# A change to a kernel

A Trainium2 kernel in raw Bass. Each change is traced through the code before it is run; then its result is given, and at the end why.

## The inputs

From the reference program:

~~~python
kernel_name = 'mk_flamingo_gated_d2_seqx_r8_46c3a9'
~~~

The reference program's inputs, by name, type and shape:

~~~text
x: float32 [16, 128, 256]
ctx_2048: float32 [16, 128, 256]
mask_Bx1x2048_fk1: float32 [16, 1, 256]
g_xattn: float32 [2]
g_ffn: float32 [2]
L0_xattn_Wq: float32 [128, 128]
L0_xattn_bq: float32 [128]
L0_xattn_Wk: float32 [128, 128]
L0_xattn_bk: float32 [128]
L0_xattn_Wv: float32 [128, 128]
L0_xattn_bv: float32 [128]
L0_ffn_gate_w: float32 [1024, 256]
L0_ffn_gate_b: float32 [1024]
L0_ffn_val_w: float32 [1024, 256]
L0_ffn_val_b: float32 [1024]
L0_ffn_out_w: float32 [256, 1024]
L0_ffn_out_b: float32 [256]
L1_xattn_q_w: float32 [256, 2048]
L1_xattn_q_b: float32 [2048]
L1_xattn_k_w: float32 [256, 2048]
L1_xattn_k_b: float32 [2048]
L1_xattn_v_w: float32 [256, 2048]
L1_xattn_v_b: float32 [2048]
L1_xattn_ki_w: float32 [256, 2048]
L1_xattn_ki_b: float32 [2048]
L1_xattn_vi_w: float32 [256, 2048]
L1_xattn_vi_b: float32 [2048]
L1_xattn_o_w: float32 [2048, 256]
L1_xattn_o_b: float32 [256]
L1_xattn_nq_s: float32 [2048]
L1_xattn_nkt_s: float32 [2048]
L1_xattn_nki_s: float32 [2048]
L1_ffn_positions: int32 [2, 128]
L1_ffn_ln1_w: float32 [256]
L1_ffn_ln2_w: float32 [256]
L1_ffn_q_w: float32 [3072, 256]
L1_ffn_kv_w: float32 [4160, 256]
L1_ffn_o_w: float32 [256, 2048]
L1_ffn_gate_w: float32 [16, 256]
L1_ffn_w1: float32 [16, 352, 256]
L1_ffn_w2: float32 [16, 256, 176]
L1_ffn_sh_gu_w: float32 [704, 256]
L1_ffn_sh_down_w: float32 [256, 352]
~~~

## The kernel

This version passes the check below. Parts that the changes do not touch are left out, as marked.

~~~python
import numpy as np
from contextlib import ExitStack
import concourse.bass as bass
from concourse import mybir
from concourse.bass import ds
F32 = mybir.dt.float32
F32R = mybir.dt.float32r
BF16 = mybir.dt.bfloat16
ALU = mybir.AluOpType
ACT = mybir.ActivationFunctionType
AX = mybir.AxisListType
P = 128
BATCHES, TOKENS, DIM = 16, 128, 256
# ... lines 14 to 20 left out
ROUND = 12582912.0
class Scope:
# ... lines 23 to 29 left out
    def sb(self, name, shape, dt=F32):
        return self.stack.enter_context(self.nc.sbuf_tensor(f"{self.tag}_{name}", shape, dt))
    def ps(self, name, shape, dt=F32):
        return self.stack.enter_context(self.nc.psum_tensor(f"{self.tag}_{name}", shape, dt))
    def sem(self, name):
        self.sems.append(self.nc.alloc_semaphore(f"{self.tag}_{name}"))
        return self.sems[-1]
def after(eng, sem, value):
    if not (isinstance(value, int) and value <= 0):
        eng.wait_ge(sem, value)
# ... lines 40 to 51 left out
    x = stack.enter_context(nc.sbuf_tensor("x_sb", [P, BATCHES, DIM], F32))
    ident = stack.enter_context(nc.sbuf_tensor("ident", [P, P], F32))
# ... lines 54 to 89 left out
def attend_channels(nc, res, io, gate, work):
    x_sb, ident = res["x"], res["ident"]
    with ExitStack() as stack:
# ... lines 93 to 106 left out
        tg = s.sb("tg", [P, 1])
# ... lines 108 to 134 left out
        add = s.sb("add", [P, DIM])
# ... lines 136 to 141 left out
        ld_x, ld_c, ld_m = ([s.sem(f"{n}{k}") for k in range(2)] for n in ("ld_x", "ld_c", "ld_m"))
# ... lines 143 to 147 left out
        nbias_ready, xn_ready = s.sem("nbias_ready"), s.sem("xn_ready")
# ... lines 149 to 158 left out
        sent = [s.sem(f"sent{p}") for p in range(2)]
# ... lines 160 to 213 left out
        with nc.Block() as block:
# ... lines 215 to 236 left out
                def gather(b):
                    p, i = b % 2, b // 2
                    sp.wait_ge(out_copied, 2 * b + 2)
                    if b >= 2:
                        sp.wait_ge(moved[p], 32 * i)
                    for r in range(A_SLOTS):
                        a = A_ROWS * r
                        for part in range(2):
                            sp.dma_start(heads[p, part].rearrange("(r j d) t -> r d j t", r=A_SLOTS, j=A_TILES)[r],
                                         osb[a + A_HD * part:a + A_HD * part + A_HD, p, :, :])\
                              .then_inc(sent[p], 16)
                    sp.wait_ge(sent[p], 128 * (i + 1))
                    after(sp, x_done, 3 * (b - 1))
                    sp.dma_start(num[:, p, :], heads[p, 0]).then_inc(moved[p], 16)
                    sp.dma_start(den[:, p, :], heads[p, 1]).then_inc(moved[p], 16)
# ... lines 252 to 402 left out
            def _(pe):
# ... lines 404 to 465 left out
                def weigh(b, j):
# ... lines 467 to 472 left out
                    for t in range(2):
                        for v in range(A_SLOTS):
                            r = (v + 2) % A_SLOTS
                            mm = pe.matmul(out[A_ROWS * r:A_ROWS * r + A_ROWS, j % 2, :],
                                           vT[:, b % A_BUFS, t, A_TILES * r + j, :],
                                           prob[:, (U * b + A_SLOTS * j + v) % PR, t, :], start=(t == 0), stop=(t == 1),
                                           skip_group_check=True)
# ... lines 480 to 563 left out
def bit_linear_ffn(nc, res, gate_w, val_w, out_w, bias, bias_part, out_b, gate, blank_rows, work):
    x_sb, ident = res["x"], res["ident"]
    HID = 4 * DIM
# ... lines 567 to 570 left out
    with ExitStack() as stack:
        s = Scope(nc, stack, "b")
        raw = s.sb("raw", [P, 3, KT * HID])
# ... lines 574 to 584 left out
        tg = s.sb("tg", [P, 1])
# ... lines 586 to 623 left out
        xT_ps = s.ps("xT", [P, KT, P], BF16)
# ... lines 625 to 628 left out
        consts_ready, tanh_ready, obt_ready, warm_done = (s.sem(n) for n in ("consts", "tanh", "obt_r", "warm_d"))
        rows_blank, xr_own = s.sem("rows_blank"), s.sem("xr_own")
        ln_own, var_ready, rstd_ready, xn_ready = (s.sem(n) for n in ("ln_own", "var_r", "rstd_r", "xn_r"))
# ... lines 632 to 637 left out
        xr_ready, xq_ready, xT_psum, xT_ready = (s.sem(n) for n in ("xr_r", "xq_r", "xT_psum", "xT_r"))
# ... lines 639 to 650 left out
        with nc.Block() as block:
            @block.sync
            def _(sp):
# ... lines 654 to 657 left out
                sp.dma_start(g[:, :], gate.broadcast_to([P, 1])).then_inc(ld_b, 16)
                sp.dma_start(obb[:, :], out_b.broadcast_to([P, DIM])).then_inc(ld_b, 16)
# ... lines 660 to 663 left out
                                     sT[k][lo * (b - a):lo * (b - a) + b - a, :]).then_inc(ld_s, 16)
                sp.wait_ge(gram_psum, 4)
# ... lines 666 to 673 stand in the diff
                  .then_inc(filled, 16)
            @block.gpsimd
            def _(pool):
                pool.memset(half[:, :], -0.5).then_inc(consts_ready, 1)
                pool.memset(ones[:, :], 1.0).then_inc(consts_ready, 1)
                pool.memset(back[:, :], ROUND).then_inc(consts_ready, 1)
                pool.tensor_copy(identb[:, :], ident[:, :]).then_inc(consts_ready, 1)
# ... lines 681 to 706 left out
            def _(act):
# ... lines 708 to 742 left out
                def silu(n, c):
# ... lines 744 to 1058 left out
GB = 4
GROUPS = BATCHES // GB
QUADS = HEADS // 4
GT = GB * TOKENS
UNITS = GROUPS * 4
def prepare_tokens(nc, x_sb, ident, xn, xTh, xTl, eps, weight=None, centre=False, fetch=None, saved=None):
# ... lines 1065 to 1071 left out
        wb = s.sb("wb", [P, DIM])
        turned = [s.ps(f"turned{k}", [P, KT, 2, P]) for k in range(4)]
        ld, consts, own = s.sem("ld"), s.sem("consts"), s.sem("own")
        var_ready, rstd_ready, xn_ready = s.sem("var_ready"), s.sem("rstd_ready"), s.sem("xn_ready")
        turned_psum, hi_ready, lo_ready = s.sem("turned_psum"), s.sem("hi_ready"), s.sem("lo_ready")
        PAIRS = BATCHES // 2
# ... lines 1078 to 1160 left out
        raw, rkb = work.turned_context(), work.key_rows()
# ... lines 1162 to 1173 left out
        tg = s.sb("tg", [P, 1])
# ... lines 1175 to 1177 left out
        ld_c, ld_b = loads
        consts, own = s.sem("consts"), s.sem("own")
        var_ready, rstd_ready, nbias_ready, xn_ready = (s.sem(n) for n in ("var_ready", "rstd_ready", "nbias_ready",
                                                                           "xn_ready"))
        turned_psum, hi_ready, lo_ready = s.sem("turned_psum"), s.sem("hi_ready"), s.sem("lo_ready")
# ... lines 1183 to 1422 left out
def attend_tokens(nc, tag, x_sb, ident, q_parts, kv_parts, first, cols, gate, rowmul, rqs, nrqs, spare=None):
    normed = cols is not None
    QC = 4 * HD
    with ExitStack() as stack:
# ... lines 1427 to 1453 left out
            tg = s.sb("tg", [P, 1])
# ... lines 1455 to 1486 left out
        with nc.Block() as block:
# ... lines 1488 to 1492 left out
                def load(i):
                    if not isinstance(i, int):
                        sp.wait_ge(wqk_lo, i * 4)
                        first.load_qk(sp, i)
                        sp.wait_ge(wo_lo, i * 4)
                        first.load_v(sp, i)
                    sp.wait_ge(wv_lo, i + 1)
                    sp.dma_start(raw_vo[:, :].rearrange("p (h c) -> p h c", h=4), first.w[3][:, ds(i * 4, 4), :])\
                      .then_inc(ld_o, 16)
# ... lines 1502 to 1710 left out
            def _(dve):
# ... lines 1712 to 1718 left out
                def scale_k(i, h):
# ... lines 1720 to 1722 left out
                    for n in range(2):
                        for kt in range(KT):
                            ins = dve.tensor_tensor(raw_qk[:, 1, kt, c], raw_qk[:, 1, kt, c], knorm[:, n, c], ALU.mult)
# ... lines 1726 to 1730 left out
                def split_qk(i, h):
                    dve.wait_ge(wqk_hi, i * 4 + h + 1)
                    c = slice(HD * h, HD * h + HD)
                    for kt in range(KT):
                        ins = dve.tensor_tensor(wqkv_l[:, 0:2, kt, c], raw_qk[:, :, kt, c],
# ... lines 1736 to 1763 left out
                def shift(t, k):
                    g_, p = k // 4, k % 2
# ... lines 1766 to 1778 left out
                def rest_oT(t, k):
                    dve.wait_ge(oT_hi, t + 1)
                    o, i_, hi = oT_l[:, k % 2, :, :], oT_ps[:, :, :], oT_h[:, k % 2, :, :].bitcast(F32)
                    if normed:
                        ins = dve.scalar_tensor_tensor(o, i_, bv[:, k % 4:k % 4 + 1], hi, ALU.add, ALU.subtract)
                    else:
                        ins = dve.tensor_tensor(o, i_, hi, ALU.subtract)
                    ins.then_inc(oT_lo, 1)
                def add_group(i, k):
                    g_ = ((k - 3) // 4) % 4
# ... lines 1789 to 1829 left out
def text_free_attention(nc, res, work, ctx_in, w, cols, key_norm, out_b, gate):
    x_sb, ident = res["x"], res["ident"]
    with ExitStack() as stack:
# ... lines 1833 to 1839 left out
        first = QuadWeights(nc, stack, "cw", w, key_norm)
        with ExitStack() as inner:
# ... lines 1842 to 1846 left out
            loads = ld_c, ld_b = i.sem("ld_c"), i.sem("ld_b")
            def fetch(sp):
                sp.dma_start(ctx_sb[:, :, 0:DIM], ctx_in.rearrange("b p n -> p b n")).then_inc(ld_c, 16)
                sp.dma_start(ob[:, :], out_b.broadcast_to([P, DIM])).then_inc(ld_b, 16)
                sp.dma_start(g[:, :], gate.broadcast_to([P, 1])).then_inc(ld_b, 16)
                first.fetch(sp)
            prepare_text_free(nc, work, x_sb, ident, xn, ctx_sb, xTh, xTl, cTh, cTl, rqs, nrqs, ob, g, loads, fetch)
        attend_tokens(nc, "ca", x_sb, ident, (xTh, xTl), (cTh, cTl), first, cols, gate, work.key_rows(), rqs, nrqs,
                      work.weights[1][:, :, :].rearrange("p h c -> p (h c)"))
EXPERTS, EXPERT_HID, SHARED_HID, TOPK = 16, 176, 352, 4
# ... lines 1857 to 1864 stand in the diff
EARLY = 5
RAW_BUFS = 5
IN_FLIGHT = 3
SH_TILES, SH_ROWS = 3, 118
TABLE = 80
PLANE = BATCHES * TOKENS
PLANES = 2
Y_BUFS = 4
class ExpertWeights:
    def __init__(self, nc, stack, w, w2):
        s = Scope(nc, stack, "mw")
        self.w, self.w2 = w, w2
        self.down = s.sb("down", [HALF_HID, EXPERTS * D_COLS])
        self.raw = s.sb("raw", [P, RAW_BUFS, W_COLS])
# ... lines 1879 to 1889 stand in the diff
           .then_inc(self.w_hi, 1)
    def split_lo(self, dve, big, e):
        c = 2 * W_COLS * e
        dve.wait_ge(self.w_hi, e + 1)
        dve.tensor_tensor(big[:, c + W_COLS:c + 2 * W_COLS], self.raw[:, e % RAW_BUFS, :],
# ... lines 1895 to 1900 stand in the diff
    spare = [EARLY * 2 * W_COLS]
    def borrow(count):
        spare[0] += count
        return big[:, spare[0] - count:spare[0]]
    xTh, xTl = (borrow(KT * toks).rearrange("p (k t) -> p k t", k=KT) for _ in range(2))
    hid_h, hid_l = (borrow(2 * GT).rearrange("p (a t) -> p a t", a=2) for _ in range(2))
    gu_hf, gu_lf = (borrow(2 * KT * SHARED_HID) for _ in range(2))
    d_hf, d_lf = (borrow(SH_TILES * DIM)[0:SH_ROWS, :] for _ in range(2))
    gu_h, gu_l = (a.rearrange("p (n k c) -> p n k c", n=2, k=KT) for a in (gu_hf, gu_lf))
# ... lines 1910 to 1917 stand in the diff
        raw_gu = s.sb("raw_gu", [P, 2 * KT * SHARED_HID])
        raw_d = s.sb("raw_d", [SH_ROWS, SH_TILES * DIM])
        stats = s.sb("stats", [P, BATCHES, 6])
        mv = s.sb("mv", [P, BATCHES, 2])
# ... lines 1922 to 1928 stand in the diff
        sh = s.sb("sh", [P, BATCHES, EXPERTS])
        e = s.sb("e", [P, BATCHES, PAD])
        top = s.sb("top", [P, BATCHES, 8])
# ... lines 1932 to 1940 left out
        ends = s.sb("ends", [P, EXPERTS])
# ... lines 1942 to 1948 stand in the diff
        hid = s.sb("hid", [P, 2, GT])
        turned = [s.ps(f"turned{k}", [P, KT, 2, P]) for k in range(4)]
        flat = [a[:, :, :, :].rearrange("p k b t -> p (k b t)") for a in turned]
        g_ps, u_ps = flat[0:2], flat[2:4]
        l_ps = s.ps("l", [P, BATCHES, 2, EXPERTS])
# ... lines 1954 to 1959 stand in the diff
        xn_ready, turned_psum, x_hi, x_lo = s.sem("xn_ready"), s.sem("turned_psum"), s.sem("x_hi"), s.sem("x_lo")
# ... lines 1961 to 1972 stand in the diff
            @block.sync
# ... lines 1974 to 1987 stand in the diff
            @block.gpsimd
            def _(pool):
# ... lines 1990 to 1993 left out
                pool.memset(passed[:, :, EXPERTS:EXPERTS + 1], 0.0).then_inc(consts_set, 1)
# ... lines 1995 to 2016 stand in the diff
                    pe.wait_ge(xn_ready, 2 * m + 2)
# ... lines 2018 to 2021 left out
                    mm.then_inc(turned_psum, 1)
# ... lines 2023 to 2034 left out
                def tally():
# ... lines 2036 to 2040 left out
                    mm.then_inc(n_psum, 1)
                    pe.matmul(c_ps[:, 0:BATCHES, :], tri[:, :], chosen[:, :, :], start=True, stop=False,
                              skip_group_check=True)
                    for b in range(BATCHES - 1):
                        left = BATCHES - 1 - b
                        mm = pe.matmul(c_ps[:, b + 1:BATCHES, :], ones[:, :],
# ... lines 2047 to 2052 stand in the diff
                    if t == 0:
                        pe.wait_ge(sh_lo, 2)
                    for n, ps, free, done in ((0, g_ps, silu_ready, g_psum), (1, u_ps, hid_ready, u_psum)):
# ... lines 2056 to 2062 left out
                def down(t):
# ... lines 2064 to 2068 left out
                    for b in range(GB):
                        ah, al = (a[r, p, P * b:P * b + P] for a in (hid_h, hid_l))
                        pe.matmul(acc[:, b, :], ah, d_h[r, j, :], start=(j == 0 and b % 2 == 0), stop=False,
                                  skip_group_check=True)
                        pe.matmul(acc[:, b, :], ah, d_l[r, j, :], start=False, stop=False, skip_group_check=True)
                        mm = pe.matmul(acc[:, b, :], al, d_h[r, j, :], start=False, stop=(j == SH_TILES - 1),
                                       skip_group_check=True)
# ... lines 2076 to 2081 left out
                for t in range(UNITS_S + 2):
                    if t < UNITS_S:
# ... lines 2084 to 2089 stand in the diff
            def _(act):
                def gates(t):
                    r = slice(0, width(t % SH_TILES))
                    act.wait_ge(g_psum, t + 1)
                    after(act, hid_ready, t - 1)
                    act.activation(silu[r, t % 2, :], g_ps[t % 2][r, :], ACT.Silu).then_inc(silu_ready, 1)
                def round_hid(t):
                    r = slice(0, width(t % SH_TILES))
# ... lines 2098 to 2103 stand in the diff
                    act.wait_ge(turned_psum, m + 1)
                    act.activation(xTh[:, :, 2 * P * m:2 * P * m + 2 * P],
                                   turned[m % 4][:, :, :, :].rearrange("p k b t -> p k (b t)"), ACT.Copy).then_inc(x_hi, 1)
                act.wait_ge(ld_s, 32)
                act.activation(gu_hf, raw_gu[:, :], ACT.Copy).then_inc(sh_hi, 1)
                act.activation(d_hf, raw_d[:, :], ACT.Copy).then_inc(sh_hi, 1)
                act.wait_ge(ld_c, 32)
# ... lines 2111 to 2114 left out
                act.activation(first.tg[:, :], g[:, :], ACT.Tanh).then_inc(tanh_ready, 1)
                for n in range(EARLY):
                    first.split_hi(act, big, n)
                for t in range(UNITS_S):
# ... lines 2119 to 2124 stand in the diff
                    first.split_hi(act, big, n)
            @block.vector
            def _(dve):
                links = [0]
                def chained(ins):
                    links[0] += 1
                    ins.then_inc(own, 1)
                    dve.wait_ge(own, links[0])
# ... lines 2133 to 2140 left out
                def hidden(t):
# ... lines 2142 to 2145 left out
                    dve.tensor_tensor(hid[r, p, :], silu[r, p, :], u_ps[p][r, :], ALU.mult).then_inc(hid_ready, 1)
                def rest_hid(t):
                    p, r = t % 2, slice(0, width(t % SH_TILES))
                    dve.wait_ge(hid_hi, t + 1)
                    dve.tensor_tensor(hid_l[r, p, :], hid[r, p, :], hid_h[r, p, :].bitcast(F32), ALU.subtract)\
                       .then_inc(hid_lo, 1)
                def add_group(g_):
# ... lines 2153 to 2160 stand in the diff
                                          times.unsqueeze(2).broadcast_to([P, TABLE, EXPERTS - 1]), ALU.is_le)\
                           .then_inc(table_own, 1)
                    if k == 1:
                        dve.wait_ge(table_own, 1)
                        dve.tensor_tensor(first.pick[:, :, :], passed[:, :, 0:EXPERTS], passed[:, :, 1:EXPERTS + 1],
                                          ALU.subtract).then_inc(table_own, 1)
                    if k == 2:
                        dve.tensor_reduce(owner[:, :], passed[0:1, :, 1:EXPERTS], AX.X, ALU.add).then_inc(table_own, 1)
                        dve.wait_ge(table_own, 3)
                        dve.tensor_scalar(first.etab[0:1, 0, :], owner[:, :], float(2 * W_COLS), None, ALU.mult)\
                           .then_inc(table_own, 1)
                        dve.tensor_scalar(first.etab[0:1, 1, :], owner[:, :], float(D_COLS), None, ALU.mult)\
                           .then_inc(table_own, 1)
# ... lines 2174 to 2233 left out
                dve.wait_ge(c_psum, 1)
                chained(dve.tensor_tensor(place[:, :, :], c_ps[:, 0:BATCHES, :],
                                          base[:, :].unsqueeze(1).broadcast_to([P, BATCHES, EXPERTS]), ALU.add))
                chained(dve.tensor_tensor(place[:, :, :], place[:, :, :], chosen[:, :, :], ALU.mult))
# ... lines 2238 to 2255 stand in the diff
                    first.split_lo(dve, big, n)
# ... lines 2257 to 2289 stand in the diff
        BATCH_LOAD = 16
        KEEP = (24, 34, 44, 54)
        at_gu, at_d = {}, {}
        def all_sent(eng):
            for k in range(Y_BUFS):
# ... lines 2295 to 2318 stand in the diff
                    load_plane(sp, n, 0)
                for n in range(GROUPS):
                    b = slice(GB * n, GB * n + GB)
                    sp.wait_ge(added, PLANES * (n + 1))
                    sp.dma_start(out[b].rearrange("b p n -> p b n"), x_sb[:, b, :]).then_inc(stored, 16)
                sp.wait_ge(stored, 16 * GROUPS)
            @block.gpsimd
# ... lines 2326 to 2338 stand in the diff
                    act.wait_ge(gu_psum, t + 1)
                    after(act, hid_ready, t - 1)
                    act.activation(silu[:, t % 2, :], gu_ps[t % 2][:, 0:EXPERT_HID], ACT.Silu).then_inc(silu_ready, 1)
                def copy_y(t):
                    act.wait_ge(y_psum, t + 1)
                    after(act, sent[t % Y_BUFS], 16 * (t // Y_BUFS))
                    act.activation(ysb[:, t % Y_BUFS, :], y_ps[t % 2][:, 0:DIM], ACT.Copy).then_inc(y_copied, 1)
# ... lines 2346 to 2366 left out
            def _(pe):
                def turn_x(t):
                    pe.wait_ge(x_in[t % X_BUFS], 16 * (t // X_BUFS + 1))
                    after(pe, x_lo, t - 1)
                    for k in range(KT):
                        mm = pe.transpose(xT_ps[t % 2][:, k, :], xg[:, t % X_BUFS, P * k:P * k + P], ident[:, :])
                    mm.then_inc(xT_psum, 1)
                def gates_and_values(t):
                    if t % BATCH_LOAD == 0:
                        n = min(BATCH_LOAD, NT - t)
                        for row, table, top in ((0, at_gu, 2 * W_COLS), (1, at_d, D_COLS)):
                            _, got = nc.values_load_multi_w_load_instructions(
                                first.etab[0:1, row, t:t + n], engines=(mybir.EngineType.PE,), min_val=0,
# ... lines 2380 to 2409 left out
                for i in range(-2, NT + 2):
# ... lines 2411 to 2414 left out
                    if 0 <= i - 1 < NT:
                        turn_h(i - 1)
                    if 0 <= i + 2 < NT:
# ... lines 2418 to 2444 stand in the diff
                    dve.wait_ge(x_hi, t + 1)
                    dve.tensor_tensor(xl[:, t % 2, :, :], xT_ps[t % 2][:, 0:KT, :], xh[:, t % 2, :, :].bitcast(F32),
                                      ALU.subtract).then_inc(x_lo, 1)
# ... lines 2448 to 2466 stand in the diff
                for n in range(GROUPS):
                    b = slice(GB * n, GB * n + GB)
# ... lines 2469 to 2475 stand in the diff
    scale = float(QHD) ** -0.5
    with ExitStack() as inner:
# ... lines 2478 to 2485 left out
        with nc.Block() as block:
# ... lines 2487 to 2490 left out
            def _(pool):
# ... lines 2492 to 2495 left out
                pool.affine_select(out=causal[:, :, :], in_=causal[:, :, :], compare_op=ALU.is_ge,
                                   fill=-1.0e9 / scale, base=0, pattern=[[0, GB], [-1, TOKENS]],
                                   channel_multiplier=1).then_inc(blank, 1)
        quads = QuadWeights(nc, inner, "dw", w, None)
        with nc.sbuf_tensor("d_xn1", [P, BATCHES, DIM], F32) as xn:
# ... lines 2501 to 2503 left out
    with ExitStack() as middle:
        m = Scope(nc, middle, "w")
        big = m.sb("all", [P, EXPERTS * 2 * W_COLS], F32R)
        first = ExpertWeights(nc, middle, expert_w, expert_d)
        sort_and_share(nc, x_sb, ident, first, big, ln2, gate_w, gu_w, down_w, consts, gate, slots, filled)
        routed_experts(nc, x_sb, ident, first, big, before, slots, results, out)
def gated_layers(nc, io, out):
    with ExitStack() as stack:
# ... lines 2512 to 2518 stand in the diff
            attend_channels(nc, res, io, io["g_xattn"][0:1, 0:1], work)
            bit_linear_ffn(nc, res, io["b_gate_w"], io["b_val_w"], io["b_out_w"], io["b_bias"], io["b_bias_part"],
                           io["b_out_b"], io["g_ffn"][0:1, 0:1], (slots, results, io["d_fill"], filled), work)
# ... lines 2522 to 2526 left out
def lay_out(inputs):
# ... lines 2528 to 2542 left out
    rows = np.zeros((4, 2, A_TILES * A_SLOTS, A_ROWS), np.float32)
# ... lines 2544 to 2590 left out
    down = np.zeros((SH_TILES * SH_ROWS, DIM), sd.dtype)
    down[:SHARED_HID] = sd.T
# ... lines 2593 to 2604 stand in the diff
    from concourse.bass_utils import run_bass_kernel_spmd
    nc = bacc.Bacc("TRN2", target_bir_lowering=False, num_devices=1)
# ... lines 2607 to 2613 left out
~~~

## The check

Each version is built for the chip and then run in the instruction-level simulator with its race detector on. The run must end, and the outputs must be finite and agree with the reference within bounds. A version can fail by a data race, a semaphore race, a deadlock, NaN or inf, wrong values, a read of memory that it has not written, or a refusal by the build. The simulator fills memory that was never written with NaN and refuses most reads of bytes that still belong to an earlier tile. The race detector takes semaphore waits and drains, with what follows from them, as order. Queue order serves between TensorE's matmuls and transposes, except in the row-tile case below; on another engine it does not order a compute instruction's write after an earlier compute instruction's read, whatever the distance. It also counts as data races, when nothing orders them, two engines on one PSUM bank and 32-partition quadrant, reads included; two matmuls from different row tiles of one tiling mode into one bank and quadrant; and two Pool instructions in which different Q7 cores both read or both write the same 16 partitions, the cores being counted from each operand's start partition. A wait on an engine's compute instruction covers its earlier compute instructions. Most reads of SBUF or PSUM bytes last written under another tensor's name are refused, padding included.

## Change 1, to the kernel above

~~~diff
--- before.py
+++ after.py
@@ -666,8 +666,7 @@
                 sp.wait_ge(bsum_ready, 1)
                 sp.dma_start(work.turned_context(), work.ctxT).then_inc(work.ld_ct, 16)
                 slots, results, fill, filled = blank_rows
-                sp.dma_start(slots.rearrange("(u r) n -> u r n", r=Y_BUFS * P),
-                             fill.unsqueeze(0).broadcast_to([TABLE // Y_BUFS, Y_BUFS * P, ROW])).then_inc(filled, 16)
+                sp.dma_start(slots[0:1, :], fill[0:1, :]).then_inc(filled, 16)
                 zeroed = PLANES * PLANE + Y_BUFS * P
                 sp.dma_start(results.rearrange("(u r) n -> u r n", r=Y_BUFS * P),
                              fill[:, 0:DIM].unsqueeze(0).broadcast_to([zeroed // (Y_BUFS * P), Y_BUFS * P, DIM]))\
@@ -1857,8 +1856,8 @@
 QHD = 192
 PAIRS_ALL = BATCHES * TOKENS * TOPK
 SLOT_TILES = PAIRS_ALL // P + EXPERTS - 1
-META = 2 * EXPERTS
-ROW = DIM + META
+ROW = DIM + EXPERTS
+X_BUFS = BATCHES
 HALF_HID = EXPERT_HID // 2
 W_COLS = KT * 2 * EXPERT_HID
 D_COLS = 2 * DIM
@@ -1879,11 +1878,18 @@
         self.tg = s.sb("tg", [P, 1])
         self.etab = s.sb("etab", [P, 2, TABLE], mybir.dt.int32)
         self.pick = s.sb("pick", [P, TABLE, EXPERTS], BF16)
+        self.rows = s.sb("rows", [P, X_BUFS, ROW])
+        self.ids = s.sb("ids", [P, TABLE], mybir.dt.int32)
+        self.dest = s.sb("dest", [P, TABLE], mybir.dt.int32)
+        self.x_in = [s.sem(f"x_in{k}") for k in range(X_BUFS)]
         self.ld_d = s.sem("ld_d")
         self.ld_e = [s.sem(f"ld_e{k}") for k in range(RAW_BUFS)]
         self.w_hi, self.w_lo = s.sem("w_hi"), s.sem("w_lo")
     def load(self, sp, e):
         sp.dma_start(self.raw[:, e % RAW_BUFS, :], self.w[e]).then_inc(self.ld_e[e % RAW_BUFS], 16)
+    def gather(self, pool, slots, t):
+        pool.indirect_dma_start(self.rows[:, t % X_BUFS, :], None, slots[:, :],
+                                bass.IndirectOffsetOnAxis(self.ids[:, t:t + 1], 0)).then_inc(self.x_in[t % X_BUFS], 16)
     def split_hi(self, act, big, e):
         act.wait_ge(self.ld_e[e % RAW_BUFS], 16 * (e // RAW_BUFS + 1))
         act.activation(big[:, 2 * W_COLS * e:2 * W_COLS * e + W_COLS], self.raw[:, e % RAW_BUFS, :], ACT.Copy)\
@@ -1895,6 +1901,8 @@
                           big[:, c:c + W_COLS].bitcast(F32), ALU.subtract).then_inc(self.w_lo, 1)
 def sort_and_share(nc, x_sb, ident, first, big, ln2, gate_w, gu_w, down_w, consts, gate, slots, filled):
     PAD = EXPERTS + 4
+    LANE = 1
+    DEEP = 4
     PAIRS = BATCHES // 2
     UNITS_S = GROUPS * SH_TILES
     toks = BATCHES * TOKENS
@@ -1910,8 +1918,8 @@
     d_h, d_l = (a.rearrange("p (j c) -> p j c", j=SH_TILES) for a in (d_hf, d_lf))
     with ExitStack() as stack:
         s = Scope(nc, stack, "e")
-        cons = s.sb("cons", [P, P + BATCHES])
-        steps = s.sb("steps", [P, EXPERTS * EXPERTS + TABLE])
+        cons = s.sb("cons", [P, P + LANE])
+        steps = s.sb("steps", [P, EXPERTS * EXPERTS + 3 * TABLE + P])
         g = s.sb("g", [P, 1])
         wb = s.sb("wb", [P, DIM])
         raw_g = s.sb("raw_g", [P, KT, EXPERTS])
@@ -1922,7 +1930,7 @@
         var = s.sb("var", [P, BATCHES])
         half = s.sb("half", [P, BATCHES])
         rstd = s.sb("rstd", [P, BATCHES])
-        rows = s.sb("rows", [P, BATCHES, ROW])
+        rows = first.rows
         gw = s.sb("gw", [P, KT, 2, EXPERTS], F32R)
         logits = s.sb("logits", [P, BATCHES, EXPERTS])
         mx = s.sb("mx", [P, BATCHES])
@@ -1942,7 +1950,14 @@
         base = s.sb("base", [P, EXPERTS])
         place = sh
         first4 = s.sb("first4", [P, BATCHES, 8])
-        idx = s.sb("idx", [P, BATCHES, TOPK], mybir.dt.int32)
+        tile_of = s.sb("tile_of", [P, BATCHES, TOPK])
+        lane_of = s.sb("lane_of", [P, BATCHES, TOPK])
+        in_tile = s.sb("in_tile", [P, DEEP, TOPK, TABLE], BF16)
+        found = s.sb("found", [P, 2, TABLE])
+        wanted = s.sb("wanted", [P, 2, TABLE])
+        loose = raw_gu[:, :].bitcast(BF16)
+        in_lane = loose[:, 0:DEEP * TOPK * P].rearrange("p (n k c) -> p n k c", n=DEEP, k=TOPK)
+        named = s.sb("named", [P, DEEP, TOPK, 2, TABLE], BF16)
         passed = s.sb("passed", [P, TABLE, EXPERTS + 1], BF16)
         owner = s.sb("owner", [1, TABLE])
         silu = s.sb("silu", [P, 2, GT])
@@ -1954,6 +1969,7 @@
         c_ps = s.ps("c", [P, 2 * BATCHES, EXPERTS])
         acc = s.ps("acc", [P, GB, DIM])
         n_ps = l_ps[:, 0, 0, :]
+        f_ps = l_ps[:, :, :, :].rearrange("p b a e -> p (b a e)")[:, 0:2 * TABLE]
         ld_n, ld_g, ld_c, ld_t, ld_s = s.sem("ld_n"), s.sem("ld_g"), s.sem("ld_c"), s.sem("ld_t"), s.sem("ld_s")
         half_set, own_stats, var_ready, rstd_ready = (s.sem(n) for n in ("half_set", "own_stats", "var_ready",
                                                                          "rstd_ready"))
@@ -1961,12 +1977,13 @@
         gw_hi, gw_lo, l_psum = s.sem("gw_hi"), s.sem("gw_lo"), s.sem("l_psum")
         consts_set, own, shifted, exp_ready = s.sem("consts_set"), s.sem("own"), s.sem("shifted"), s.sem("exp_ready")
         tanh_ready, tri_ready, chosen_ready = s.sem("tanh_ready"), s.sem("tri_ready"), s.sem("chosen_ready")
-        token_set, c_psum, n_psum = s.sem("token_set"), s.sem("c_psum"), s.sem("n_psum")
-        idx_ready, meta_ready, sh_hi, sh_lo = s.sem("idx_ready"), s.sem("meta_ready"), s.sem("sh_hi"), s.sem("sh_lo")
+        c_psum, n_psum = s.sem("c_psum"), s.sem("n_psum")
+        meta_ready, sh_hi, sh_lo = s.sem("meta_ready"), s.sem("sh_hi"), s.sem("sh_lo")
+        lane_ready, tile_ready, named_ready = s.sem("lane_ready"), s.sem("tile_ready"), s.sem("named_ready")
+        found_psum, ids_ready, rows_stored = s.sem("found_psum"), s.sem("ids_ready"), s.sem("rows_stored")
         g_psum, u_psum, silu_ready, hid_ready = s.sem("g_psum"), s.sem("u_psum"), s.sem("silu_ready"), s.sem("hid_ready")
         hid_hi, hid_lo, acc_psum, x_added = s.sem("hid_hi"), s.sem("hid_lo"), s.sem("acc_psum"), s.sem("x_added")
         table_own = s.sem("table_own")
-        sent_rows = [s.sem(f"sent_rows{k}") for k in range(IN_FLIGHT)]
         def width(j):
             return min(SH_ROWS, SHARED_HID - SH_ROWS * j)
         with nc.Block() as block:
@@ -1974,14 +1991,18 @@
             def _(sp):
                 sp.dma_start(wb[:, :], ln2.broadcast_to([P, DIM])).then_inc(ld_n, 16)
                 sp.dma_start(raw_g[:, :, :], gate_w).then_inc(ld_g, 16)
-                sp.dma_start(cons[:, :], consts[:, 0:P + BATCHES]).then_inc(ld_c, 16)
-                sp.dma_start(steps[:, :], consts[:, P + BATCHES:]).then_inc(ld_c, 16)
+                sp.dma_start(cons[:, :], consts[:, 0:P + LANE]).then_inc(ld_c, 16)
+                sp.dma_start(steps[:, :], consts[:, P + LANE:]).then_inc(ld_c, 16)
                 sp.dma_start(g[:, :], gate.broadcast_to([P, 1])).then_inc(ld_t, 16)
                 sp.dma_start(raw_gu[:, :], gu_w).then_inc(ld_s, 16)
                 sp.dma_start(raw_d[:, :], down_w).then_inc(ld_s, 16)
                 for n in range(RAW_BUFS):
                     first.load(sp, n)
                 sp.dma_start(first.down[:, :], first.w2).then_inc(first.ld_d, 16)
+                sp.wait_ge(meta_ready, 1)
+                sp.wait_ge(xn_ready, BATCHES)
+                sp.dma_start(slots[1:1 + BATCHES * TOKENS, :].rearrange("(b p) c -> p b c", p=P), rows[:, :, :])\
+                    .then_inc(rows_stored, 16)
                 for n in range(RAW_BUFS, EXPERTS):
                     sp.wait_ge(first.w_lo, n - RAW_BUFS + 1)
                     first.load(sp, n)
@@ -1995,22 +2016,14 @@
                 pool.wait_ge(half_set, 1)
                 pool.wait_ge(var_ready, 1)
                 pool.tensor_tensor(rstd[:, :], var[:, :], half[:, :], ALU.pow).then_inc(rstd_ready, 1)
-                pool.wait_ge(ld_c, 32)
-                pool.tensor_copy(rows[:, :, DIM + EXPERTS:ROW],
-                                 cons[:, P:P + BATCHES].unsqueeze(2).broadcast_to([P, BATCHES, EXPERTS]))\
-                    .then_inc(token_set, 1)
                 pool.wait_ge(filled, 32)
-                pool.wait_ge(token_set, 1)
-                pool.wait_ge(idx_ready, 1)
-                pool.wait_ge(meta_ready, 1)
-                for b in range(BATCHES):
-                    for k in range(TOPK):
-                        n = TOPK * b + k
-                        after(pool, sent_rows[n % IN_FLIGHT], 16 * (n // IN_FLIGHT))
-                        pool.indirect_dma_start(slots[:, :], bass.IndirectOffsetOnAxis(idx[:, b, k:k + 1], 0),
-                                                rows[:, b, :], None).then_inc(sent_rows[n % IN_FLIGHT], 16)
-                for k in range(IN_FLIGHT):
-                    pool.wait_ge(sent_rows[k], 16 * len(range(k, BATCHES * TOPK, IN_FLIGHT)))
+                pool.wait_ge(rows_stored, 16)
+                pool.wait_ge(turned_psum, PAIRS)
+                pool.wait_ge(ids_ready, 1)
+                for n in range(X_BUFS):
+                    if n >= IN_FLIGHT:
+                        pool.wait_ge(first.x_in[n - IN_FLIGHT], 16)
+                    first.gather(pool, slots, n)
             @block.tensor
             def _(pe):
                 def turn(m):
@@ -2047,6 +2060,14 @@
                                        chosen[:, b:b + 1, :].broadcast_to([P, left, EXPERTS]), start=False,
                                        stop=(b == BATCHES - 2), skip_group_check=True)
                     mm.then_inc(c_psum, 1)
+                def find(b):
+                    pe.wait_ge(lane_ready, b + 1)
+                    pe.wait_ge(named_ready, 2 * b + 2)
+                    for k in range(TOPK):
+                        mm = pe.matmul(f_ps, in_lane[:, b % DEEP, k, :], named[:, b % DEEP, k, :, :].rearrange("p v c -> p (v c)"),
+                                       start=(b == 0 and k == 0), stop=(b == BATCHES - 1 and k == TOPK - 1),
+                                       skip_group_check=True)
+                    mm.then_inc(found_psum, 1)
                 def gates_and_values(t):
                     (g_, j), p = divmod(t, SH_TILES), t % 2
                     r, c, tok = slice(0, width(j)), slice(SH_ROWS * j, SH_ROWS * j + width(j)), slice(GT * g_, GT * g_ + GT)
@@ -2084,6 +2105,9 @@
                         gates_and_values(t)
                     if t == 1:
                         tally()
+                    if 3 <= t < 3 + PAIRS:
+                        find(2 * (t - 3))
+                        find(2 * (t - 3) + 1)
                     if t >= 2:
                         down(t - 2)
             @block.scalar
@@ -2098,6 +2122,14 @@
                     act.wait_ge(hid_ready, t + 1)
                     after(act, acc_psum, t - 1)
                     act.activation(hid_h[r, t % 2, :], hid[r, t % 2, :], ACT.Copy).then_inc(hid_hi, 1)
+                def name(b):
+                    act.wait_ge(tile_ready, b + 1)
+                    act.wait_ge(ld_c, 32)
+                    after(act, found_psum, b - DEEP + 1)
+                    act.activation(named[:, b % DEEP, :, 0, :], in_tile[:, b % DEEP, :, :], ACT.Copy, scale=cons[:, P:P + 1])\
+                        .then_inc(named_ready, 1)
+                    act.activation(named[:, b % DEEP, :, 1, :], in_tile[:, b % DEEP, :, :], ACT.Copy, scale=float(b))\
+                        .then_inc(named_ready, 1)
                 act.wait_ge(ld_g, 16)
                 act.activation(gw[:, :, 0, :], raw_g[:, :, :], ACT.Copy).then_inc(gw_hi, 1)
                 for m in range(PAIRS):
@@ -2119,6 +2151,9 @@
                     gates(t)
                     if t >= 1:
                         round_hid(t - 1)
+                    if 2 <= t < 2 + PAIRS:
+                        name(2 * (t - 2))
+                        name(2 * (t - 2) + 1)
                 round_hid(UNITS_S - 1)
                 act.wait_ge(acc_psum, UNITS_S)
                 for n in range(EARLY, EXPERTS):
@@ -2153,8 +2188,12 @@
                     dve.wait_ge(acc_psum, SH_TILES * (g_ + 1))
                     b = slice(GB * g_, GB * g_ + GB)
                     dve.tensor_tensor(x_sb[:, b, :], x_sb[:, b, :], acc[:, :, :], ALU.add).then_inc(x_added, 1)
+                squared = EXPERTS * EXPERTS
+                times = steps[:, squared:squared + TABLE]
+                lanes = steps[:, squared + TABLE:squared + TABLE + P]
+                offset = steps[:, squared + TABLE + P:squared + 2 * TABLE + P]
+                trash = steps[:, squared + 2 * TABLE + P:squared + 3 * TABLE + P]
                 def tables(k):
-                    times = steps[:, EXPERTS * EXPERTS:EXPERTS * EXPERTS + TABLE]
                     if k == 0:
                         dve.tensor_tensor(passed[:, :, 1:EXPERTS],
                                           ends[:, 0:EXPERTS - 1].unsqueeze(1).broadcast_to([P, TABLE, EXPERTS - 1]),
@@ -2238,18 +2277,44 @@
                 for b in range(BATCHES):
                     ins = dve.max(first4[:, b, :], place[:, b, :])
                 chained(ins)
-                dve.tensor_scalar(idx[:, :, :], first4[:, :, 0:TOPK], -1.0, None, ALU.add).then_inc(idx_ready, 1)
+                chained(dve.tensor_scalar(tile_of[:, :, :], first4[:, :, 0:TOPK], 1.0 / P, -64.5 / P, ALU.mult, ALU.add))
+                chained(dve.tensor_scalar(tile_of[:, :, :], tile_of[:, :, :], ROUND, None, ALU.add))
+                chained(dve.tensor_scalar(tile_of[:, :, :], tile_of[:, :, :], ROUND, None, ALU.subtract))
+                chained(dve.scalar_tensor_tensor(lane_of[:, :, :], tile_of[:, :, :], -float(P), first4[:, :, 0:TOPK],
+                                                 ALU.mult, ALU.add))
+                def locate(b):
+                    after(dve, found_psum, b - DEEP + 1)
+                    dve.tensor_tensor(in_lane[:, b % DEEP, :, :], lane_of[:, b, :].unsqueeze(2).broadcast_to([P, TOPK, P]),
+                                      lanes.unsqueeze(1).broadcast_to([P, TOPK, P]), ALU.is_equal).then_inc(lane_ready, 1)
+                    after(dve, named_ready, 2 * (b - DEEP + 1))
+                    dve.tensor_tensor(in_tile[:, b % DEEP, :, :], tile_of[:, b, :].unsqueeze(2).broadcast_to([P, TOPK, TABLE]),
+                                      times.unsqueeze(1).broadcast_to([P, TOPK, TABLE]), ALU.is_equal).then_inc(tile_ready, 1)
+                def identify():
+                    dve.wait_ge(found_psum, BATCHES)
+                    chained(dve.tensor_copy(found[:, :, :].rearrange("p v c -> p (v c)"), f_ps))
+                    chained(dve.scalar_tensor_tensor(wanted[:, 0, :], found[:, 1, :], float(P), found[:, 0, :],
+                                                     ALU.mult, ALU.add))
+                    dve.tensor_scalar(first.ids[:, :], wanted[:, 0, :], 1.0, None, ALU.mult).then_inc(ids_ready, 1)
+                    chained(dve.tensor_tensor(wanted[:, 1, :], wanted[:, 0, :], offset, ALU.add))
+                    chained(dve.scalar_tensor_tensor(wanted[:, 1, :], found[:, 0, :], 0.5, wanted[:, 1, :],
+                                                     ALU.is_ge, ALU.mult))
+                    chained(dve.tensor_tensor(first.dest[:, :], wanted[:, 1, :], trash, ALU.add))
                 for t in range(UNITS_S):
                     hidden(t)
                     if t >= 1:
                         rest_hid(t - 1)
+                    if 1 <= t < 1 + PAIRS:
+                        locate(2 * (t - 1))
+                        locate(2 * (t - 1) + 1)
                     if t >= SH_TILES + 1 and t % SH_TILES == 1:
                         add_group(t // SH_TILES - 1)
-                    if t < EARLY:
-                        first.split_lo(dve, big, t)
-                    if EARLY <= t < EARLY + 3:
-                        tables(t - EARLY)
+                    if t == PAIRS + 3:
+                        identify()
+                    if UNITS_S - 4 <= t < UNITS_S - 1:
+                        tables(t - UNITS_S + 4)
                 rest_hid(UNITS_S - 1)
+                for n in range(EARLY):
+                    first.split_lo(dve, big, n)
                 add_group(GROUPS - 1)
                 dve.wait_ge(acc_psum, UNITS_S)
                 for n in range(EARLY, EXPERTS):
@@ -2257,33 +2322,35 @@
                 dve.wait_ge(table_own, 5)
                 dve.wait_ge(x_added, GROUPS)
 def routed_experts(nc, x_sb, ident, first, big, before, slots, results, out):
-    X_BUFS, D_BUFS = 6, 8
+    D_BUFS = 8
     with ExitStack() as stack:
         s = Scope(nc, stack, "t")
-        xg = s.sb("xg", [P, X_BUFS, ROW])
+        xg = first.rows
         xh = s.sb("xh", [P, 2, KT, P], F32R)
         xl = s.sb("xl", [P, 2, KT, P], F32R)
         silu = s.sb("silu", [P, 2, EXPERT_HID])
         hid = s.sb("hid", [P, 2, EXPERT_HID])
         hT = s.sb("hTs", [HALF_HID, 2, 2, P])
         ysb = s.sb("ysb", [P, Y_BUFS, DIM])
-        both = s.sb("both", [P, 2, EXPERTS])
-        wd = s.sb("wd", [P, D_BUFS, 2])
-        dest = s.sb("dest", [P, D_BUFS], mybir.dt.int32)
-        pl = s.sb("pl", [P, GROUPS, PLANES, GB, DIM])
-        x0 = pl[:, 0, 0, :, :]
+        weighed = s.sb("weighed", [P, 2, EXPERTS])
+        wd = s.sb("wd", [P, D_BUFS])
+        own_pl = s.sb("pl", [P, 5, GB, DIM])
+        old_pl = first.raw[:, :, :].rearrange("p b c -> p (b c)")[:, 0:3 * GB * DIM]\
+            .rearrange("p (n b c) -> p n b c", n=3, b=GB)
+        pl = [own_pl[:, k, :, :] for k in range(5)] + [old_pl[:, k, :, :] for k in range(3)]
+        x0 = pl[0]
         xT_ps = [s.ps(f"xT{k}", [P, 2 * KT, P]) for k in range(2)]
         gu_ps = [s.ps(f"gu{k}", [P, 512]) for k in range(2)]
         hT_ps = [s.ps(f"hT{k}", [P, 4, P]) for k in range(2)]
         y_ps = [s.ps(f"y{k}", [P, 512]) for k in range(2)]
-        x_in = [s.sem(f"x_in{k}") for k in range(X_BUFS)]
+        x_in = first.x_in
         sent = [s.sem(f"sent{k}") for k in range(Y_BUFS)]
         ld_x0 = s.sem("ld_x0")
         xT_psum, x_hi, x_lo = s.sem("xT_psum"), s.sem("x_hi"), s.sem("x_lo")
         gu_psum, silu_ready, hid_ready = s.sem("gu_psum"), s.sem("silu_ready"), s.sem("hid_ready")
         hT_psum, hT_ready = s.sem("hT_psum"), s.sem("hT_ready")
         y_psum, y_copied = s.sem("y_psum"), s.sem("y_copied")
-        masked, picked, dest_ready, x_kept = s.sem("masked"), s.sem("picked"), s.sem("dest_ready"), s.sem("x_kept")
+        picked, x_kept = s.sem("picked"), s.sem("x_kept")
         planes_in = [s.sem(f"planes_in{n}_{k}") for n in range(GROUPS) for k in range(PLANES)]
         added, stored = s.sem("added"), s.sem("stored")
         NT = SLOT_TILES
@@ -2295,24 +2362,14 @@
                 eng.wait_ge(sent[k], 16 * len(range(k, NT, Y_BUFS)))
         def load_plane(eng, n, k):
             a = PLANE * k + GT * n
-            eng.dma_start(pl[:, n, k, :, :], results[a:a + GT, :].rearrange("(b p) c -> p b c", p=P))\
+            eng.dma_start(pl[PLANES * n + k], results[a:a + GT, :].rearrange("(b p) c -> p b c", p=P))\
                .then_inc(planes_in[PLANES * n + k], 16)
         with nc.Block() as block:
             @block.sync
             def _(sp):
-                def load(t):
-                    after(sp, xT_psum, t - X_BUFS + 1)
-                    after(sp, masked, t - X_BUFS + 1)
-                    sp.dma_start(xg[:, t % X_BUFS, :], slots[P * t:P * t + P, :]).then_inc(x_in[t % X_BUFS], 16)
-                for t in range(X_BUFS):
-                    load(t)
-                for t in range(X_BUFS, NT):
-                    if t in KEEP:
-                        g_ = KEEP.index(t)
-                        after(sp, x_kept, g_)
-                        sp.dma_start(x0[:, :, :], before[GB * g_:GB * g_ + GB].rearrange("b p n -> p b n"))\
-                          .then_inc(ld_x0, 16)
-                    load(t)
+                for g_ in range(GROUPS):
+                    after(sp, x_kept, g_)
+                    sp.dma_start(x0, before[GB * g_:GB * g_ + GB].rearrange("b p n -> p b n")).then_inc(ld_x0, 16)
                 all_sent(sp)
                 sp.wait_ge(x_kept, GROUPS)
                 for n in range(GROUPS):
@@ -2326,13 +2383,14 @@
             def _(pool):
                 for t in range(NT):
                     pool.wait_ge(y_copied, t + 1)
-                    pool.wait_ge(dest_ready, t + 1)
                     if t >= PLANES:
                         pool.wait_ge(sent[(t - PLANES) % Y_BUFS], 16 * ((t - PLANES) // Y_BUFS + 1))
-                    d = t % D_BUFS
-                    pool.indirect_dma_start(results[:, :], bass.IndirectOffsetOnAxis(dest[:, d:d + 1], 0),
-                                            ysb[:, t % Y_BUFS, :], None, compute_op=ALU.add)\
-                        .then_inc(sent[t % Y_BUFS], 16)
+                    pool.indirect_dma_start(results[:, :], bass.IndirectOffsetOnAxis(first.dest[:, t:t + 1], 0),
+                                            ysb[:, t % Y_BUFS, :], None, compute_op=ALU.add).then_inc(sent[t % Y_BUFS], 16)
+                    if t + X_BUFS < NT:
+                        pool.wait_ge(xT_psum, t + 1)
+                        pool.wait_ge(picked, t + 1)
+                        first.gather(pool, slots, t + X_BUFS)
             @block.scalar
             def _(act):
                 def gate(t):
@@ -2418,27 +2476,17 @@
                         turn_x(i + 2)
             @block.vector
             def _(dve):
-                def mask_meta(t):
+                def pick_weight(t):
                     dve.wait_ge(x_in[t % X_BUFS], 16 * (t // X_BUFS + 1))
-                    after(dve, picked, t)
-                    dve.tensor_tensor(both[:, :, :], xg[:, t % X_BUFS, DIM:ROW].rearrange("p (a e) -> p a e", a=2),
-                                      first.pick[:, t, :].unsqueeze(1).broadcast_to([P, 2, EXPERTS]), ALU.mult)\
-                       .then_inc(masked, 1)
-                def pick_meta(t):
-                    dve.wait_ge(masked, t + 1)
                     after(dve, hid_ready, t - D_BUFS + 1)
-                    after(dve, dest_ready, t - D_BUFS + 1)
-                    dve.tensor_reduce(wd[:, t % D_BUFS, :], both[:, :, :], AX.X, ALU.add).then_inc(picked, 1)
-                def place(t):
-                    dve.wait_ge(picked, t + 1)
-                    after(dve, sent[t % Y_BUFS], 16 * ((t - D_BUFS) // Y_BUFS + 1))
-                    dve.tensor_scalar(dest[:, t % D_BUFS:t % D_BUFS + 1], wd[:, t % D_BUFS, 1:2], float(PLANE * (t % PLANES)), None,
-                                      ALU.add).then_inc(dest_ready, 1)
+                    after(dve, picked, t - 1)
+                    dve.tensor_tensor_reduce(weighed[:, t % 2, :], xg[:, t % X_BUFS, DIM:ROW], first.pick[:, t, :], 1.0, 0.0,
+                                             ALU.mult, ALU.add, wd[:, t % D_BUFS:t % D_BUFS + 1]).then_inc(picked, 1)
                 def hidden(t):
                     dve.wait_ge(silu_ready, t + 1)
                     dve.wait_ge(picked, t + 1)
                     after(dve, hT_psum, t - 1)
-                    dve.scalar_tensor_tensor(hid[:, t % 2, :], silu[:, t % 2, :], wd[:, t % D_BUFS, 0:1],
+                    dve.scalar_tensor_tensor(hid[:, t % 2, :], silu[:, t % 2, :], wd[:, t % D_BUFS:t % D_BUFS + 1],
                                              gu_ps[t % 2][:, EXPERT_HID:2 * EXPERT_HID], ALU.mult, ALU.mult)\
                        .then_inc(hid_ready, 1)
                 def rest_x(t):
@@ -2448,19 +2496,15 @@
                 def keep(g_):
                     dve.wait_ge(ld_x0, 16 * (g_ + 1))
                     b = slice(GB * g_, GB * g_ + GB)
-                    dve.scalar_tensor_tensor(x_sb[:, b, :], x_sb[:, b, :], first.tg[:, 0:1], x0[:, :, :], ALU.mult, ALU.add)\
+                    dve.scalar_tensor_tensor(x_sb[:, b, :], x_sb[:, b, :], first.tg[:, 0:1], x0, ALU.mult, ALU.add)\
                        .then_inc(x_kept, 1)
                 for i in range(-3, NT + 2):
                     if 0 <= i < NT:
                         hidden(i)
                     if 0 <= i + 3 < NT:
-                        mask_meta(i + 3)
-                    if 0 <= i + 3 < NT:
-                        pick_meta(i + 3)
+                        pick_weight(i + 3)
                     if 0 <= i + 2 < NT:
                         rest_x(i + 2)
-                    if 0 <= i + 3 < NT:
-                        place(i + 3)
                     if i in KEEP:
                         keep(KEEP.index(i))
                 dve.wait_ge(x_kept, GROUPS)
@@ -2469,7 +2513,7 @@
                     for k in range(PLANES):
                         dve.wait_ge(planes_in[PLANES * n + k], 16)
                         after(dve, added, PLANES * n + k)
-                        dve.tensor_tensor(x_sb[:, b, :], x_sb[:, b, :], pl[:, n, k, :, :], ALU.add).then_inc(added, 1)
+                        dve.tensor_tensor(x_sb[:, b, :], x_sb[:, b, :], pl[PLANES * n + k], ALU.add).then_inc(added, 1)
 def expert_layer(nc, res, w, ln1, gate_w, ln2, gu_w, down_w, expert_w, expert_d, consts, slots, results, filled, gate, out):
     x_sb, ident = res["x"], res["ident"]
     before = nc.dram_tensor("x_before", (BATCHES, TOKENS, DIM), F32, kind="Internal").ap()
@@ -2512,7 +2556,7 @@
         res = make_resident(nc, stack, io)
         s = Scope(nc, stack, "fill")
         filled = s.sem("filled")
-        slots = nc.dram_tensor("slot_rows", (TABLE * P, ROW), F32, kind="Internal").ap()
+        slots = nc.dram_tensor("token_rows", (1 + BATCHES * TOKENS, ROW), F32, kind="Internal").ap()
         results = nc.dram_tensor("slot_results", (PLANES * PLANE + Y_BUFS * P, DIM), F32, kind="Internal").ap()
         with ExitStack() as held:
             work = KeyWork(nc, held, io["c_wkT"], io["c_wqT"], io["ctxT"])
@@ -2593,12 +2637,13 @@
     out["d_down_w"] = down.reshape(SH_TILES, SH_ROWS, DIM).transpose(1, 0, 2).reshape(SH_ROWS, -1)
     lane = np.arange(P, dtype=np.float32)
     below = (lane[:, None] < lane[None, :]).astype(np.float32)
-    token = lane[:, None] + P * np.arange(BATCHES, dtype=np.float32)[None, :]
+    tiles = np.arange(TABLE)
+    spill = PLANES * PLANE + P * (tiles % Y_BUFS)[None, :] + lane[:, None]
     steps = np.concatenate([np.tril(np.ones((EXPERTS, EXPERTS), np.float32)).ravel(),
-                            np.arange(TABLE, dtype=np.float32)])
-    out["d_consts"] = np.concatenate([below, token, np.tile(steps, (P, 1))], 1)
+                            np.arange(TABLE, dtype=np.float32), lane + 1])
+    out["d_consts"] = np.concatenate([below, lane[:, None] + 1, np.tile(steps, (P, 1)),
+                                      (PLANE * (tiles % PLANES) - 1)[None, :] - spill, spill], 1).astype(np.float32)
     out["d_fill"] = np.zeros((Y_BUFS * P, ROW), np.float32)
-    out["d_fill"][:, DIM + EXPERTS:] = (PLANES * PLANE + np.arange(Y_BUFS * P) - PLANE * (np.arange(Y_BUFS * P) // P % PLANES))[:, None]
     return {n: np.ascontiguousarray(v) for n, v in out.items()}
 def kernel(**inputs):
     import concourse.bacc as bacc
~~~

### Trace

1. The diff in order.
 - `slots` fill becomes one row. `META` goes, `ROW` = 272, `X_BUFS` = 16.
 - `ExpertWeights` gains `rows`, `ids`, `dest`, `x_in` and `gather`.
 - `cons` shrinks to 129 columns and `steps` grows to 624. `idx` is replaced by `tile_of`, `lane_of`, `in_tile`, `found`, `wanted`, `named`, and `in_lane` as a bf16 view of `raw_gu`.
 - `f_ps` aliases `l_ps`.
 - The row scatter becomes one store on sp plus 16 gathers on pool.
 - PE gains `find`, ACT `name`, DVE `locate` and `identify`; `tables` and the early `split_lo` calls move.
 - The routed phase takes `xg = first.rows`, five own planes plus three in `raw`, and `pick_weight` with one fused reduce.
 - Host constants follow.

2. Constants. Host order after `below` is lane+1 (1 column), then 256 squares, 80 times, 128 lanes, 80 offsets, 80 spills. The tail is 624 columns and `steps` is 256 + 240 + 128 = 624. The slices `lanes` at 336, `offset` at 464 and `trash` at 544 agree.

3. Tile and lane arithmetic. The old `idx` was `first4 - 1`, so positions start at 1.
 - Position 1 gives -63.5/128, rounding to tile 0, lane 1. Position 128 gives 63.5/128, tile 0, lane 128. Position 129 gives 64.5/128, tile 1, lane 1.
 - Each step is chained, and `lanes` is 1 to 128, so the comparison matches.

4. `find`. The stationary operand is `in_lane` [128,128], the moving one `named` 160 columns. Values lane+1 ≤ 128 and b ≤ 15 are exact in bf16. The first matmul starts the bank and covers all 160 columns; later ones add. `l_ps` is 16·2·16·4 = 2048 bytes, one bank.

5. Ring reuse with `DEEP` = 4. `locate(4)` overwrites slot 0 after `found_psum` ≥ 1 and, for `in_tile`, `named_ready` ≥ 2. `name(4)` waits for `found_psum` ≥ 1. `locate(15)` waits for 12 and 24. These are the releases of batch b-4.

6. Can the three engines wait in a circle? At DVE trip 3, `locate(5)` needs `found_psum` 2, from `find(1)` on PE trip 3. That needs `named_ready` 4 from ACT trip 2, which needs `tile_ready` 2 from DVE trip 1. At trip 8, `locate(15)` needs `find(11)` in PE trip 8, whose names come from ACT trip 7. `identify` at trip 11 needs `find(15)` in PE trip 10. No circle.

7. Does `in_lane` overwrite `raw_gu` too early? `locate(0)` follows `hidden(0)` and `hidden(1)`, which need `silu_ready`, hence `g_psum`, hence `pe.wait_ge(sh_lo, 2)`. The splits of `raw_gu` are behind that chain. The view takes 2048 of 2816 bf16 elements.

8. `identify`. Occupied slot: ids = 128b + lane + 1, matching the store into `slots[1:...]`. Empty slot: id 0, the zero row written under `filled`. dest = id + PLANE·(tile%2) - 1, or the spill row by the `is_ge` mask. Pool waits for `filled` 32, `rows_stored` 16 and `ids_ready` before gathering, and for `turned_psum` 8 before overwriting `rows`.

9. Routed phase. The gather of t+16 waits for `xT_psum` and `picked` t+1, the two readers of that slot. `old_pl` needs 3·1024 floats of `raw`'s 5·704 = 3520.

10. SBUF space in the sort phase, since `rows` is now long-lived and several buffers are new. With KT = 2, bytes per partition:
 - resident: `x_sb` 16384, `ident` 512, sum 16896;
 - `big` 16·1408·4 = 90112;
 - `ExpertWeights`: `down` 32768, `raw` 14080, `tg` 4, `etab` 640, `pick` 2560, `rows` 16·272·4 = 17408, `ids` 320, `dest` 320, sum 68100.
 Running total 175108.

11. The sort scope itself:
 - `cons` 516, `steps` 2496, `g` 4, `wb` 1024, `raw_g` 128: 4168;
 - `raw_gu` 5632, `raw_d` 3072, `stats` 384, `mv` 128: 13384;
 - `var`, `half`, `rstd` 192, `gw` 256, `logits` 1024, `mx` 64, `sh` 1024: 15944;
 - `e` 1280, `top` 512, `ends` 64, `base` 64, `first4` 512: 18376;
 - `tile_of` and `lane_of` 512, `in_tile` 2560, `found` and `wanted` 1280, `named` 5120: 27848;
 - `passed` 2720, `owner` 320, `silu` 4096, `hid` 4096: 39080.
 The total is 175108 + 39080 = 214188 bytes, without the left-out lines, which must also hold `chosen`, `tri` and `ones` if those are allocated there.

12. The limit. The Trainium skill's SBUF page gives 224 KiB active less a 16 KiB descriptor scratch on trn2, about 208 KiB = 212992 bytes. The printed names alone are 1196 bytes above it. Could they be live at different times? `first` and `big` sit in `middle`, `x_sb` in the outermost stack, and every name in step 11 in one `ExitStack`, so all are live together. The borrowed operands (`xTh`, `gu_hf` and others) lie inside `big` and were not counted.

13. Does that count agree with the version that passes? The old form has `rows` 18432, `cons` 576, `steps` 1344, `idx` 256, and none of `ids`, `dest` or the 9472 new bytes: 214188 + 1024 + 60 - 1152 + 256 - 9472 - 640 = 204264. It leaves 8.5 KiB for unseen buffers, so it fits. The old routed phase comes to about 209900, also inside. The new one is about 208800, also inside; with all eight planes of its own it would be near 221000, above 212992 though below 224 KiB, which fits the use of `raw` for three of them. Only the sort scope exceeds the limit.

14. Weighing. Order, slot reuse, index arithmetic and data flow close on the printed lines. The allocation in the sort scope passes 208 KiB before counting anything unseen, and that is met at build time, ahead of any run. The remaining doubt is the exact size of the reserve in this builder. The forecast is a refusal for lack of SBUF space.

Verdict before the run: the build refuses it (chance of passing: 22 in 100).

### Result

The version was refused by the build.

~~~text
AssertionError: ran out of SBUF while allocating tensor e_silu (dt.float32[128, 2, 512]); need 4096B, have 2208B (base=227136, top=229344)
  line 2568, in gated_layers: expert_layer(nc, res, (io["d_wq"], io["d_wk"], io["d_wv"], io["d_wo"]), io["d_ln1"], io["d_gate_w"],
  line 2552, in expert_layer: sort_and_share(nc, x_sb, ident, first, big, ln2, gate_w, gu_w, down_w, consts, gate, slots, filled)
  line 1963, in sort_and_share: silu = s.sb("silu", [P, 2, GT])
  line 31, in sb: return self.stack.enter_context(self.nc.sbuf_tensor(f"{self.tag}_{name}", shape, dt))
~~~

## Trying a fix

Steps 10 to 12 found it: `e_silu` needs 4096B and 2208B remain between base 227136 and top 229344. Equally large `hid` follows, so 5984 bytes must go. Two-deep rings, with `named` in idle `raw_gu` space beside `in_lane`, free 5120 + 1280 = 6400.

~~~diff
--- before.py
+++ after.py
@@ -1903,5 +1903,5 @@
     PAD = EXPERTS + 4
     LANE = 1
-    DEEP = 4
+    DEEP = 2
     PAIRS = BATCHES // 2
     UNITS_S = GROUPS * SH_TILES
@@ -1958,5 +1958,6 @@
         loose = raw_gu[:, :].bitcast(BF16)
         in_lane = loose[:, 0:DEEP * TOPK * P].rearrange("p (n k c) -> p n k c", n=DEEP, k=TOPK)
-        named = s.sb("named", [P, DEEP, TOPK, 2, TABLE], BF16)
+        named = loose[:, DEEP * TOPK * P:DEEP * TOPK * (P + 2 * TABLE)]\
+            .rearrange("p (n k v c) -> p n k v c", n=DEEP, k=TOPK, v=2)
         passed = s.sb("passed", [P, TABLE, EXPERTS + 1], BF16)
         owner = s.sb("owner", [1, TABLE])
~~~

The base after `hid` becomes 227136 - 6400 + 8192 = 228928, 416 below the top. The view ends at element 2304 of 2816. `tile_ready` orders the first `name` behind both splits of `raw_gu`. At depth two, `locate(2t - 1)` in trip t needs `find(2t - 3)` in PE trip t + 1, whose names come from ACT trip t, so no circle forms. The routed phase's space and its first real run remain the risk. Chance of passing: 77 in 100.

The patched version passed the check.

The run confirms that the sort phase now fits the simulator's build, and it shows no race, deadlock or second fault; the patched version was not run on a chip. The patch cures the fault by really using less space. It gives up half the ring depth: `locate(b)` now waits for batch b-2 instead of b-4. No other printed place needs mending.

## Why change 1 failed

All `sbuf_tensor` names whose stacks are open together share one partition's bytes, and the builder places each before any program exists. Against the passing kernel the change adds 11264 bytes per partition to this phase and gives back 1340, a net growth of 9924. Counted back from the reported base, and without any padding between tensors, the old form ended at 225404, 3940 below the top; that room was all that had protected these lines.

On a chip. The build refuses this version, so no program exists and nothing reaches a chip.

The trace in hindsight. The forecast was right. Steps 10 to 12 decided it: 214188 bytes of printed names, all live together, recount exactly.

Step 13 is slightly off in "The old routed phase comes to about 209900": the listed names sum to 210020, which still fits.

Step 12's limit of 212992 came from the Trainium skill's SBUF page, while the builder counts to a top of 229344. Its base is 21140 above the 205996 printed bytes before `silu`. A 16384-byte reserve below the base plus 4756 bytes of unseen buffers and padding would fit that, but this is not shown. The step's excess of 1196 bytes was thus a lower bound; the real one is 5984. Neither run settles the reserve's size. The patched version's pass bears out the size of the excess only so far as 6400 freed bytes are enough, and it shows that the routed phase fits as well.

To carry over. When a change adds buffers to a phase that nearly fills SBUF, add up in bytes every name live with them, outer scopes included, and compare the net growth with the room the passing form had left.
